# A change to a kernel

A Trainium2 kernel in raw Bass. Each change is traced through the code before it is run; then its result is given, and at the end why.

## The inputs

From the reference program:

~~~python
kernel_name = 'mk_conv_preact_d1_conv_nchw1024_r2_cbe761'
_drawn_inputs = setup_inputs
def setup_inputs(seed: int=0):
    np.random.seed(seed)
    _w = jnp.asarray
    def _rec_inputs():
        import jax
        import jax.numpy as jnp
        _gk = jax.random.key(seed)
        x = -8.268e-05 + 0.9999 * jax.random.normal(jax.random.fold_in(_gk, 1), (32, 512, 28, 28), jnp.float32)
        return x
    x = _rec_inputs()
    def _L0_conv_setup():
        import jax, jax.numpy as jnp
        import numpy as np
        GROUPS = 4
        WEIGHT_LEVELS = 16
        ACT_LEVELS = 16
        BN_EPS = 1e-05
        def ste_round(v):
            return v + jax.lax.stop_gradient(jnp.round(v) - v)
        key = jax.random.key(seed)
        k_x, k_w = jax.random.split(key)
        B, C, H, W = (32, 512, 28, 28)
        Cg = C // GROUPS
        x = jax.random.normal(k_x, (B, C, H, W), dtype=jnp.float32)
        weight = jax.random.normal(k_w, (C, Cg), dtype=jnp.float32) * 0.05
        return {'x': x, 'weight': weight, 'lW': jnp.float32(-0.15), 'uW': jnp.float32(0.15), 'lA': jnp.float32(-2.0), 'uA': jnp.float32(2.0), 'gamma': jnp.ones((C,), jnp.float32), 'beta': jnp.zeros((C,), jnp.float32), 'running_mean': jnp.zeros((C,), jnp.float32), 'running_var': jnp.ones((C,), jnp.float32)}
    _L0_conv_all = _L0_conv_setup()
    _L0_conv_in = {k: v for k, v in _L0_conv_all.items() if k in ('weight', 'lW', 'uW', 'lA', 'uA', 'gamma', 'beta', 'running_mean', 'running_var')}
    del _L0_conv_all
    return {'x': x, 'L0_conv_weight': _L0_conv_in['weight'], 'L0_conv_lW': _L0_conv_in['lW'], 'L0_conv_uW': _L0_conv_in['uW'], 'L0_conv_lA': _L0_conv_in['lA'], 'L0_conv_uA': _L0_conv_in['uA'], 'L0_conv_gamma': _L0_conv_in['gamma'], 'L0_conv_beta': _L0_conv_in['beta'], 'L0_conv_running_mean': _L0_conv_in['running_mean'], 'L0_conv_running_var': _L0_conv_in['running_var']}
def setup_inputs(seed=0):
    import zlib
    import numpy as np
    out = dict(_drawn_inputs(seed))
    spreads = {'L0_conv_gamma': (1.0, 0.2),
     'L0_conv_beta': (0.0, 0.28),
     'L0_conv_running_mean': (0.0, 0.271),
     'L0_conv_running_var': (1.0, 0.2)}
    factors = {}
    for name, (base, spread) in spreads.items():
        noise = np.random.default_rng([zlib.crc32(name.encode()), seed]).standard_normal(out[name].shape)
        drawn = base * np.exp(spread * noise) if base else spread * noise
        out[name] = jnp.asarray(drawn.astype(out[name].dtype))
    for name, factor in factors.items():
        out[name] = (out[name] * factor).astype(out[name].dtype)
    return out
~~~

## The kernel

This version passes the check below. Lines that stand in the diff are not repeated here, as marked.

~~~python
from contextlib import ExitStack
import concourse.bass as bass
from concourse import mybir
ALU = mybir.AluOpType
ACT = mybir.ActivationFunctionType
AXIS = mybir.AxisListType
F32 = mybir.dt.float32
BF16 = mybir.dt.bfloat16
I16 = mybir.dt.int16
P = 128
CONV_GROUPS = 4
NORM_GROUPS = 32
NORM_EPS = 1e-5
BN_EPS = 1e-5
LEVELS = 16
TOP = float(LEVELS - 1)
RING = 12
# ... lines 18 to 29 stand in the diff
    B, C, H, W = x.shape
    G = CONV_GROUPS
    HW = H * W
    HALF = HW // 2
    PER_NORM = C // NORM_GROUPS
# ... lines 35 to 42 stand in the diff
        return 2 if n == 0 else 3
    def affine_on_act(n):
        return 2 if n >= B - HELPED else 0
    def y_pool_until(n):
        return sum(G - affine_on_act(i) for i in range(n + 1))
    def y_act_until(n):
        return sum(affine_on_act(i) for i in range(n + 1))
    def q_act_until(n):
        return sum(quant_on_act(i) for i in range(n + 1))
    def q_pool_until(n):
        return sum(G - quant_on_act(i) for i in range(n + 1))
    def squares_until(u):
        return sum(2 * (G - stats_on_dve(i)) for i in range(u + 1))
    def squares_before(n):
# ... lines 57 to 64 stand in the diff
        def ps(name, shape, dtype):
            return ctx.enter_context(nc.psum_tensor(name, shape, dtype))
        def sem(name):
            return ctx.enter_context(nc.semaphore(name))
        images = sb("images", [P, RING, G, HW], F32)
# ... lines 70 to 96 stand in the diff
        bounds = cols[:, 4]
        w_rng = sb("w_rng", [P, 2], F32)
        a_rng = sb("a_rng", [P, 2], F32)
        bn = sb("bn", [P, 5, G], F32)
        floor = sb("floor", [P, G], F32)
        eps = sb("eps", [P, 2], F32)
        early = sb("early", [P, 1], F32)
        ident = sb("ident", [P, P], F32)
        avg = sb("avg", [P, P], F32)
        avg_one = sb("avg_one", [P, P], F32)
        avg_n = sb("avg_n", [P, P], F32)
        prod = ps("prod", [P, SETS, 2, 512], F32)
        mean_ps = ps("mean_ps", [P, 512], F32)
# ... lines 110 to 119 stand in the diff
        consts_done = sem("consts_done")
        cols_turned = sem("cols_turned")
        cols_done = sem("cols_done")
        ranges_done = sem("ranges_done")
        floor_done = sem("floor_done")
        w_scaled = sem("w_scaled")
        w_turned = sem("w_turned")
        w_ready = sem("w_ready")
        prep_step = sem("prep_step")
        consts_step = sem("consts_step")
        bn_done = sem("bn_done")
        bn_summed = sem("bn_summed")
        summed = sem("summed")
        squared = sem("squared")
        mean_done = sem("mean_done")
        gmean_done = sem("gmean_done")
        dev_step = sem("dev_step")
        dev_done = sem("dev_done")
        var_done = sem("var_done")
        std_done = sem("std_done")
        rough_done = sem("rough_done")
        coef_step = sem("coef_step")
        coef_done = sem("coef_done")
        q_act = sem("q_act")
        q_pool = sem("q_pool")
        capped = sem("capped")
        multiplied = sem("multiplied")
        y_pool = sem("y_pool")
        y_act = sem("y_act")
        final = sem("final")
# ... lines 150 to 184 stand in the diff
            act.dma_start(limit_row[:], limits).then_inc(limits_in, DMA)
# ... lines 186 to 192 stand in the diff
                if first or n < SINGLE:
# ... lines 194 to 237 stand in the diff
            def image_sums(n):
                for g in range(stats_on_dve(n // 2), G):
                    take_sum(n, g)
            def image_squares(n):
                for g in range(stats_on_dve(n // 2), G):
                    take_squares(n, g)
            def image_stats(n):
                image_sums(n)
                image_squares(n)
# ... lines 247 to 264 stand in the diff
                        image_sums(m)
                    if u < PAIRS:
                        deviation(u)
                    if m < B:
                        image_squares(m)
                    for g in range(G - affine_on_act(n + 1), G):
                        affine(n + 1, g)
                else:
                    for g in range(G - affine_on_act(n + 1), G):
                        affine(n + 1, g)
# ... lines 275 to 281 stand in the diff
            step = [0]
            def chained(ins):
                step[0] += 1
                ins.then_inc(consts_step, 1)
                pool.wait_ge(consts_step, step[0])
            nc.gpsimd.memset(eps[:, 0:1], NORM_EPS)
            nc.gpsimd.memset(eps[:, 1:2], 0.5 * NORM_EPS).then_inc(eps_done, 1)
            nc.gpsimd.memset(three_halves[:], 1.5)
            nc.gpsimd.memset(one_row[:], 1.0)
            nc.gpsimd.memset(coef_add[:, 0, 0], 0.0)
            nc.gpsimd.memset(coef_add[:, 0, 1], 1.0)
            nc.gpsimd.memset(coef_mul[:, 0, 1:2], 1.0)
            nc.gpsimd.memset(coef_mul[:, 1, 1:2], -1.0)
            nc.gpsimd.memset(minus_half[:], -0.5)
            nc.gpsimd.memset(ident[:], 0.0)
# ... lines 297 to 310 stand in the diff
            nc.gpsimd.tensor_scalar(bn[:, 3], bn[:, 2], 1.0 / (TOP * TOP), None, ALU.mult)
            chained(nc.gpsimd.tensor_tensor(bn[:, 4], bn[:, 2], cols[:, 2], ALU.mult))
            nc.gpsimd.tensor_tensor(floor[:], bn[:, 4], cols[:, 1], ALU.subtract).then_inc(floor_done, 1)
# ... lines 314 to 333 stand in the diff
                pool.wait_ge(coef_step, LINKS * u + k)
            def coefficients(u):
                par = u % 2
                pool.wait_ge(rough_done, u + 1)
                if u >= 2:
# ... lines 339 to 358 stand in the diff
                                        ALU.add).then_inc(y_pool, 1)
            def quantise(n):
                u, j = n // 2, n % 2
                if j == 0:
# ... lines 363 to 369 stand in the diff
                                            ALU.add).then_inc(q_pool, 1)
            deviations(0)
            pool.wait_ge(ranges_done, 1)
            coefficients(0)
            quantise(0)
            for n in range(-1, B - 1):
                mine = G - affine_on_act(n + 1)
                if n % 2 == 0 and (n + 2) // 2 < PAIRS:
                    coefficients((n + 2) // 2)
                for g in range(mine):
                    affine(n + 1, g)
                    if n % 2 and g == 0 and (n + 3) // 2 < PAIRS:
                        deviations((n + 3) // 2)
                if n + 2 < B:
                    quantise(n + 2)
        @block.vector
        def _(dve):
            step = [0]
            def chained(ins):
                step[0] += 1
                ins.then_inc(prep_step, 1)
                dve.wait_ge(prep_step, step[0])
            def half_stats(n, g, h):
                u, j = n // 2, n % 2
                if h == 0 and (g == 0 or n < SINGLE):
                    wait_image(dve, n, g)
                if (j, g, h) == (0, 0, 0) and u >= 2:
                    dve.wait_ge(dev_done, u - 1)
                two = stats[:, u % 2, j, g, 2 * h:2 * h + 2].rearrange("p s k -> p (s k)")
                nc.vector.bn_stats(two, images[:, n % RING, g, h * HALF:(h + 1) * HALF]).then_inc(bn_done, 1)
# ... lines 400 to 409 stand in the diff
                dve.wait_ge(q_act, q_act_until(n))
# ... lines 411 to 419 stand in the diff
            def image_stats(n):
                for g in range(stats_on_dve(n // 2)):
                    for h in range(2):
                        half_stats(n, g, h)
            def rough_rstd(u):
                dve.wait_ge(std_done, u + 1)
                nc.vector.reciprocal(rough[:], std[:]).then_inc(rough_done, 1)
# ... lines 427 to 434 stand in the diff
            chained(nc.vector.reciprocal(a_rng[:, 1:2], a_rng[:, 0:1]))
            nc.vector.tensor_scalar(coef_mul[:, 0, 0:1], a_rng[:, 1:2], TOP, None, ALU.mult)
            nc.vector.tensor_scalar(coef_mul[:, 1, 0:1], a_rng[:, 1:2], -TOP, None, ALU.mult)
            nc.vector.tensor_scalar(coef_add[:, 1, 0], a_rng[:, 1:2].to_broadcast([P, 2 * G]), bounds[:, 2:3], -TOP,
# ... lines 439 to 460 stand in the diff
            group_stats(2, 2)
            image_stats(3)
            sum_stats(1)
            cap(0)
            image_stats(4)
            for n in range(B):
                m = n + AHEAD
                finish(n, 0)
                finish(n, 1)
                if n == 0:
                    rough_rstd(1)
# ... lines 472 to 484 stand in the diff
                    rough_rstd((n + 3) // 2)
# ... lines 486 to 547 stand in the diff
            pe.wait_ge(w_ready, 1)
# ... lines 549 to 563 stand in the diff
    import numpy as np
    import concourse.bacc as bacc
    from concourse.bass_utils import run_bass_kernel_spmd
    nc = bacc.Bacc("TRN2", target_bir_lowering=False, num_devices=1)
    arrays = {
        "in_x": np.ascontiguousarray(inputs["x"]),
        "in_weight": np.ascontiguousarray(inputs["L0_conv_weight"]),
        "in_limits": np.stack([np.asarray(inputs[n]).reshape(1) for n in _LIMITS], axis=1),
        "in_channel_params": np.stack([np.asarray(inputs[n]) for n in _CHANNEL_PARAMS]),
    }
    args = [nc.dram_tensor(n, a.shape, mybir.dt.from_np(a.dtype), kind="ExternalInput").ap() for n, a in arrays.items()]
    args.append(nc.dram_tensor("out", arrays["in_x"].shape, F32, kind="ExternalOutput").ap())
    fused_norm_quantised_conv(nc, *args)
    result = run_bass_kernel_spmd(nc, [arrays], core_ids=[0])
    return result.results[0]["out"]
~~~

## The check

Each version is built for the chip and then run in the instruction-level simulator with its race detector on. The run must end, and the outputs must be finite and agree with the reference within bounds. A version can fail by a data race, a semaphore race, a deadlock, NaN or inf, wrong values, a read of memory that it has not written, or a refusal by the build. The simulator fills memory that was never written with NaN and refuses most reads of bytes that still belong to an earlier tile.

## Change 1, to the kernel above

~~~diff
--- before.py
+++ after.py
@@ -18,12 +18,12 @@
 PARTS = 3
 AHEAD = 5
 SINGLE = 2
-HELPED = 4
+HELPED = 3
 ACT_STORES = 30
 SETS = 3
-PSUM_SET = ((0, 2, 1, 2), (0, 1, 2, 1))
-SET_LAST_USED = (4, 3, 3, 2)
-BODY = 4
+PSUM_SET = ((0, 1, 2, 0), (1, 2, 0, 1))
+ORDER = (0, 2, 1, 3)
+BODY = 2
 SUBSETS = 4
 DMA = 16
 def fused_norm_quantised_conv(nc, x, weight, limits, channel_params, out):
@@ -35,8 +35,15 @@
     COUNT = HW // SUBSETS
     PAIRS = B // 2
     assert C == G * P and B % 2 == 0 and HALF <= nc.vector.BN_STATS_FMAX and HALF % 2 == 0
-    x_v = x.rearrange("b (g p) h w -> b p g (h w)", p=P)
-    out_v = out.rearrange("b (g p) h w -> b p g (h w)", p=P)
+    HP = P // 2
+    LOW, HIGH = slice(0, HP), slice(HP, P)
+    GROUPS = ((LOW, slice(0, G, G - 1)), (HIGH, slice(1, G - 1)))
+    def by_pairs(t):
+        return t.rearrange("b (g i t) h w -> b g i (t h w)", g=G, t=2)
+    x_v, out_v = by_pairs(x), by_pairs(out)
+    w_v = weight.rearrange("(g i t) c -> g i (t c)", g=G, t=2)
+    def pairs_of(tile):
+        return tile.rearrange("p (y t) f -> p y (t f)", t=2)
     def stats_on_dve(u):
         return 3 if u < 2 else 2
     def quant_on_act(n):
@@ -57,8 +64,8 @@
         return sum(G - stats_on_dve(i // 2) for i in range(n))
     def halves_until(u):
         return sum(4 * stats_on_dve(i) for i in range(u + 1))
-    def output_group(g):
-        return (g + G - 1) % G
+    def first_on_act(n):
+        return G - quant_on_act(n)
     with ExitStack() as ctx:
         def sb(name, shape, dtype):
             return ctx.enter_context(nc.sbuf_tensor(name, shape, dtype))
@@ -70,27 +77,31 @@
         levels = sb("levels", [P, 2, G, HW], I16)
         codes = sb("codes", [P, 2, G, HW], BF16)
         stats = sb("stats", [P, 2, 2, G, SUBSETS, 3], F32)
-        sums = sb("sums", [P, 2, 2, 2, G], F32)
+        sums = sb("sums", [P, 2, 2, G], F32)
         unused = sb("unused", [P, 2, HW], BF16)
-        gmean = sb("gmean", [P, 2, 2, G], F32)
+        gmean = sb("gmean", [P, 2, 2, 2], F32)
         dev = sb("dev", [P, 2, G, SUBSETS], F32)
-        dev2 = sb("dev2", [P, 2, G, SUBSETS], F32)
-        half_var = sb("half_var", [P, 2 * G], F32)
-        std = sb("std", [P, 2, G], F32)
-        rough = sb("rough", [P, 2, G], F32)
-        newt = sb("newt", [P, 3, 2 * G], F32)
-        three_halves = sb("three_halves", [P, 2 * G], F32)
+        dev2 = sb("dev2", [P, 2 * G, SUBSETS], F32)
+        dev2_half = sb("dev2_half", [P, 2 * G, SUBSETS // 2], F32)
+        dev2_sum = sb("dev2_sum", [P, 2, G], F32)
+        half_var = sb("half_var", [P, G], F32)
+        std = sb("std", [P, G], F32)
+        rough = sb("rough", [P, G], F32)
+        newt = sb("newt", [P, 3, G], F32)
+        three_halves = sb("three_halves", [P, G], F32)
         minus_half = sb("minus_half", [P, G], F32)
-        norm = sb("norm", [P, 2, 2 * G], F32)
-        scaled = sb("scaled", [P, 2, 2, 2 * G], F32)
+        norm = sb("norm", [P, 2, G], F32)
+        scaled = sb("scaled", [P, 2, 2, G], F32)
         coef = sb("coef", [P, 2, 2, 2, 2 * G], F32)
         coef_mul = sb("coef_mul", [P, 2, 2], F32)
         coef_add = sb("coef_add", [P, 2, 2, 2 * G], F32)
         w_raw = sb("w_raw", [P, G, P], F32)
         w_lev = sb("w_lev", [P, G, P], I16)
         w_rest = sb("w_rest", [P, G, P], F32)
-        w_t = sb("w_t", [P, PARTS, G, P], BF16)
+        w_t = sb("w_t", [P, PARTS, 2, 2, P], BF16)
+        w_sorted = w_raw[:].rearrange("p g (s y i) -> p (g s y i)", s=2, y=2).rearrange("p (t s y i) -> p t s y i", t=2, s=2, y=2)
         rows = sb("rows", [4 * G, P], F32)
+        rows_twice = sb("rows_twice", [4 * G, 2, 2, HP], F32)
         limit_row = sb("limit_row", [1, 4], F32)
         one_row = sb("one_row", [1, P], F32)
         cols = sb("cols", [P, 5, G], F32)
@@ -110,10 +121,12 @@
         var_ps = ps("var_ps", [P, 512], F32)
         prep_ps = prod[:, 0, 0].rearrange("p (g o) -> p g o", g=G)
         cols_ps = prod[:, 1, 0]
-        first_loaded = [[sem(f"first_loaded{n}_{g}") for g in range(G)] for n in range(SINGLE)]
+        w_parts = w_t[:].rearrange("p n t s o -> p n (t s) o")
+        first_loaded = [[sem(f"first_loaded{n}_{y}") for y in range(2)] for n in range(SINGLE)]
         x_loaded = [sem(f"x_loaded{j}") for j in range(RING)]
         stored = [sem(f"stored{j}") for j in range(RING)]
         rows_in = sem("rows_in")
+        rows_ready = sem("rows_ready")
         limits_in = sem("limits_in")
         weights_in = sem("weights_in")
         eps_done = sem("eps_done")
@@ -150,35 +163,46 @@
         block = ctx.enter_context(nc.Block())
         def wait_image(engine, n, g):
             if n < SINGLE:
-                engine.wait_ge(first_loaded[n][g], DMA)
+                engine.wait_ge(first_loaded[n][g // 2], 2 * DMA)
             else:
-                engine.wait_ge(x_loaded[n % RING], DMA * (n // RING + (1 if n % RING >= SINGLE else 0)))
+                engine.wait_ge(x_loaded[n % RING], 2 * DMA * (n // RING + (1 if n % RING >= SINGLE else 0)))
+        def store_image(engine, n):
+            engine.wait_ge(final, G * n + G)
+            for part, groups in GROUPS:
+                engine.dma_start(out_v[n, groups].rearrange("y i f -> i y f"),
+                                 pairs_of(images[part, n % RING])).then_inc(stored[n % RING], DMA)
         @block.sync
         def _(sync):
             for n in range(SINGLE):
-                for g in (0, G - 1, 1, 2):
-                    sync.dma_start(images[:, n, g], x_v[n][:, g]).then_inc(first_loaded[n][g], DMA)
+                for y in range(2):
+                    for part, groups in GROUPS:
+                        sync.dma_start(pairs_of(images[part, n])[:, y],
+                                       x_v[n, groups][y]).then_inc(first_loaded[n][y], DMA)
                 if n == 0:
-                    sync.dma_start(w_raw[:], weight.rearrange("(g o) i -> o g i", o=P)).then_inc(weights_in, DMA)
+                    for part, groups in GROUPS:
+                        sync.dma_start(pairs_of(w_raw[part]),
+                                       w_v[groups].rearrange("y i f -> i y f")).then_inc(weights_in, DMA)
             def load(n):
                 j = n % RING
                 if n >= RING:
-                    sync.wait_ge(stored[j], DMA * (n // RING))
-                sync.dma_start(images[:, j], x_v[n]).then_inc(x_loaded[j], DMA)
-            def store(n):
-                sync.wait_ge(final, G * n + G)
-                sync.dma_start(out_v[n], images[:, n % RING]).then_inc(stored[n % RING], DMA)
+                    sync.wait_ge(stored[j], 2 * DMA * (n // RING))
+                for part, groups in GROUPS:
+                    sync.dma_start(pairs_of(images[part, j]),
+                                   x_v[n, groups].rearrange("y i f -> i y f")).then_inc(x_loaded[j], DMA)
             for n in range(SINGLE, B):
                 load(n)
             for n in range(ACT_STORES, B - 1):
-                store(n)
-            for g in range(G):
-                o = output_group(g)
-                sync.wait_ge(final, G * (B - 1) + g + 1)
-                sync.dma_start(out_v[B - 1][:, o], images[:, (B - 1) % RING, o]).then_inc(stored[(B - 1) % RING], DMA)
+                store_image(sync, n)
+            j = (B - 1) % RING
+            for k in range(G):
+                y, t = ORDER[k] // 2, ORDER[k] % 2
+                sync.wait_ge(final, G * (B - 1) + k + 1)
+                for part, groups in GROUPS:
+                    sync.dma_start(out_v[B - 1, groups][y][:, t * HW:(t + 1) * HW],
+                                   images[part, j, ORDER[k]]).then_inc(stored[j], DMA)
             for j in range(RING):
                 stores = len(range(j, B, RING)) + (G - 1 if j == (B - 1) % RING else 0)
-                sync.wait_ge(stored[j], DMA * stores)
+                sync.wait_ge(stored[j], 2 * DMA * stores)
         @block.scalar
         def _(act):
             act.dma_start(rows[:], channel_params.rearrange("k (g p) -> (k g) p", p=P)).then_inc(rows_in, DMA)
@@ -186,7 +210,11 @@
             act.wait_ge(eps_done, 1)
             nc.scalar.activation(early[:], eps[:, 0:1], ACT.Sqrt, bias=eps[:, 1:2])
             act.wait_ge(cols_turned, 1)
-            nc.scalar.activation(cols[:], cols_ps[:, 0:5 * G], ACT.Identity).then_inc(cols_done, 1)
+            nc.scalar.activation(cols[:, 4], cols_ps[:, 8 * G:9 * G], ACT.Identity).then_inc(cols_done, 1)
+            for part, groups in GROUPS:
+                turned = cols_ps[part, 0:8 * G].rearrange("p (t k g) -> p k g t", t=2, k=4)
+                nc.scalar.activation(cols[part, 0:4].rearrange("p k (y t) -> p k y t", t=2), turned[:, :, groups],
+                                     ACT.Identity).then_inc(cols_done, 1)
             def take_sum(n, g):
                 u, j = n // 2, n % 2
                 first = g == stats_on_dve(u)
@@ -194,44 +222,45 @@
                     wait_image(act, n, g)
                 if first and n:
                     act.wait_ge(squared, squares_before(n))
-                if first and j == 0 and u >= 2:
-                    act.wait_ge(dev_done, u - 1)
-                    act.wait_ge(var_done, u - 1)
+                if first and j == 0 and u >= 1:
+                    act.wait_ge(dev_done, u)
                 nc.scalar.activation(unused[:, g % 2], images[:, n % RING, g], ACT.Identity, scale=1.0 / HW,
-                                     accum_out=sums[:, u % 2, 0, j, g:g + 1]).then_inc(summed, 1)
+                                     accum_out=sums[:, 0, j, g:g + 1]).then_inc(summed, 1)
             def take_squares(n, g):
                 u, j = n // 2, n % 2
                 act.wait_ge(summed, squares_before(n) + g - stats_on_dve(u) + 1)
+                if g == stats_on_dve(u) and j == 0 and u >= 1:
+                    act.wait_ge(var_done, u)
                 nc.scalar.activation(unused[:, g % 2], images[:, n % RING, g], ACT.Square, scale=-1.0,
-                                     bias=sums[:, u % 2, 0, j, g:g + 1],
-                                     accum_out=sums[:, u % 2, 1, j, g:g + 1]).then_inc(squared, 1)
+                                     bias=sums[:, 0, j, g:g + 1],
+                                     accum_out=sums[:, 1, j, g:g + 1]).then_inc(squared, 1)
             def copy_mean(u):
                 act.wait_ge(mean_done, u + 1)
                 if u >= 2:
                     act.wait_ge(coef_done, u - 1)
-                nc.scalar.activation(gmean[:, u % 2], mean_ps[:, 0:2 * G], ACT.Identity).then_inc(gmean_done, 1)
+                nc.scalar.activation(gmean[:, u % 2], mean_ps[:, 0:G], ACT.Identity).then_inc(gmean_done, 1)
             def deviation(u):
                 act.wait_ge(var_done, u + 1)
                 if u >= 1:
                     act.wait_ge(coef_done, u)
-                nc.scalar.activation(half_var[:], var_ps[:, 0:2 * G], ACT.Identity, bias=eps[:, 1:2], scale=0.5)
-                nc.scalar.activation(std[:], var_ps[:, 0:2 * G], ACT.Sqrt, bias=eps[:, 0:1]).then_inc(std_done, 1)
+                nc.scalar.activation(half_var[:], var_ps[:, 0:G], ACT.Identity, bias=eps[:, 1:2], scale=0.5)
+                nc.scalar.activation(std[:], var_ps[:, 0:G], ACT.Sqrt, bias=eps[:, 0:1]).then_inc(std_done, 1)
             def store(n):
                 if 0 <= n < ACT_STORES:
-                    act.wait_ge(final, G * n + G)
-                    act.dma_start(out_v[n], images[:, n % RING]).then_inc(stored[n % RING], DMA)
+                    store_image(act, n)
             def quantise(n, g):
                 u, j = n // 2, n % 2
-                if g == 0 and j == 0:
+                first = g == first_on_act(n)
+                if first and j == 0:
                     act.wait_ge(coef_done, u + 1)
-                if g == 0 and n >= 2:
+                if first and n >= 2:
                     act.wait_ge(capped, n - 1)
                 nc.scalar.activation(levels[:, n % 2, g], images[:, n % RING, g], ACT.Relu,
                                      bias=coef[:, u % 2, 1, 0, G * j + g:G * j + g + 1],
                                      scale=coef[:, u % 2, 0, 0, G * j + g:G * j + g + 1]).then_inc(q_act, 1)
             def affine(n, g):
-                u, j, o = n // 2, n % 2, output_group(g)
-                act.wait_ge(q_act, q_act_until(n - 1) + o + 1)
+                u, j, o = n // 2, n % 2, ORDER[g]
+                act.wait_ge(q_act, q_act_until(n - 1) + o - first_on_act(n) + 1)
                 here = images[:, n % RING, o]
                 nc.scalar.activation(here, here, ACT.Identity, bias=coef[:, u % 2, 1, 1, G * j + o:G * j + o + 1],
                                      scale=coef[:, u % 2, 0, 1, G * j + o:G * j + o + 1]).then_inc(y_act, 1)
@@ -247,18 +276,19 @@
             image_stats(0)
             image_stats(1)
             copy_mean(0)
-            image_stats(2)
+            image_sums(2)
             deviation(0)
+            image_squares(2)
             image_stats(3)
-            for g in range(quant_on_act(0)):
+            for g in range(first_on_act(0), G):
                 quantise(0, g)
             for n in range(-1, B - 1):
                 m = n + AHEAD
                 if n % 2:
                     u = (n + 3) // 2
-                    for g in range(quant_on_act(n + 2) if n + 2 < B else 0):
+                    for g in range(first_on_act(n + 2), G if n + 2 < B else 0):
                         quantise(n + 2, g)
-                        if g == 0 and u < PAIRS:
+                        if g == first_on_act(n + 2) and u < PAIRS:
                             copy_mean(u)
                     store(n - 1)
                     if m < B:
@@ -275,7 +305,7 @@
                     if m < B:
                         image_stats(m)
                     store(n - 1)
-                    for g in range(quant_on_act(n + 2) if n + 2 < B else 0):
+                    for g in range(first_on_act(n + 2), G if n + 2 < B else 0):
                         quantise(n + 2, g)
         @block.gpsimd
         def _(pool):
@@ -297,14 +327,15 @@
             chained(nc.gpsimd.memset(avg_one[:], 1.0 / PER_NORM))
             nc.gpsimd.affine_select(out=ident[:], in_=ident[:], compare_op=ALU.not_equal, fill=1.0, base=0,
                                     pattern=[[-1, P]], channel_multiplier=1)
-            blocks = avg_one[:].rearrange("p (b c) -> p b c", c=PER_NORM)
+            SPAN = PER_NORM // 2
+            blocks = avg_one[:].rearrange("p (b c) -> p b c", c=SPAN)
             chained(nc.gpsimd.affine_select(out=blocks, in_=blocks, compare_op=ALU.is_ge, fill=0.0, base=0,
-                                            pattern=[[-PER_NORM, P // PER_NORM], [0, PER_NORM]], channel_multiplier=1))
-            chained(nc.gpsimd.affine_select(out=blocks, in_=blocks, compare_op=ALU.is_ge, fill=0.0, base=PER_NORM - 1,
-                                            pattern=[[PER_NORM, P // PER_NORM], [0, PER_NORM]], channel_multiplier=-1))
+                                            pattern=[[-SPAN, P // SPAN], [0, SPAN]], channel_multiplier=1))
+            chained(nc.gpsimd.affine_select(out=blocks, in_=blocks, compare_op=ALU.is_ge, fill=0.0, base=SPAN - 1,
+                                            pattern=[[SPAN, P // SPAN], [0, SPAN]], channel_multiplier=-1))
             nc.gpsimd.tensor_scalar(avg[:], avg_one[:], 1.0 / SUBSETS, None, ALU.mult)
             nc.gpsimd.tensor_scalar(avg_n[:], avg_one[:], 1.0 / HW, None, ALU.mult).then_inc(consts_done, 1)
-            pool.wait_ge(cols_done, 1)
+            pool.wait_ge(cols_done, 3)
             chained(nc.gpsimd.tensor_scalar(bn[:, 0], cols[:, 3], BN_EPS, None, ALU.add))
             chained(nc.gpsimd.tensor_tensor(bn[:, 1], bn[:, 0], minus_half[:], ALU.pow))
             chained(nc.gpsimd.tensor_tensor(bn[:, 2], bn[:, 1], cols[:, 0], ALU.mult))
@@ -314,20 +345,27 @@
             nc.gpsimd.tensor_tensor(coef_add[:, 1, 1].rearrange("p (j g) -> p j g", j=2),
                                     cols[:, 1].unsqueeze(1).to_broadcast([P, 2, G]),
                                     bn[:, 4].unsqueeze(1).to_broadcast([P, 2, G]), ALU.subtract)
+            FOLDS = 3
+            def folded(u, k, ins):
+                ins.then_inc(dev_step, 1)
+                pool.wait_ge(dev_step, FOLDS * u + k)
             def deviations(u):
                 k, par = stats_on_dve(u), u % 2
                 pool.wait_ge(gmean_done, u + 1)
                 if u >= 1:
                     pool.wait_ge(var_done, u)
-                mean = gmean[:, par].unsqueeze(3)
-                nc.gpsimd.tensor_tensor(dev[:, :, 0:k], stats[:, par, :, 0:k, :, 1],
-                                        mean[:, :, 0:k].to_broadcast([P, 2, k, SUBSETS]), ALU.subtract)
-                own = sums[:, par, 0].unsqueeze(3)
-                nc.gpsimd.tensor_tensor(dev[:, :, k:G], own[:, :, k:G].to_broadcast([P, 2, G - k, SUBSETS]),
-                                        mean[:, :, k:G].to_broadcast([P, 2, G - k, SUBSETS]),
-                                        ALU.subtract).then_inc(dev_step, 1)
-                pool.wait_ge(dev_step, u + 1)
-                nc.gpsimd.tensor_tensor(dev2[:], dev[:], dev[:], ALU.mult).then_inc(dev_done, 1)
+                def mean(y, slots):
+                    return gmean[:, par, :, y:y + 1].unsqueeze(3).to_broadcast([P, 2, slots, SUBSETS])
+                nc.gpsimd.tensor_tensor(dev[:, :, 0:2], stats[:, par, :, 0:2, :, 1], mean(0, 2), ALU.subtract)
+                if k > 2:
+                    nc.gpsimd.tensor_tensor(dev[:, :, 2:k], stats[:, par, :, 2:k, :, 1], mean(1, k - 2), ALU.subtract)
+                own = sums[:, 0, :, k:G].unsqueeze(3).to_broadcast([P, 2, G - k, SUBSETS])
+                folded(u, 1, nc.gpsimd.tensor_tensor(dev[:, :, k:G], own, mean(1, G - k), ALU.subtract))
+                dev_ = dev[:].rearrange("p j g s -> p (j g) s")
+                folded(u, 2, nc.gpsimd.tensor_tensor(dev2[:], dev_, dev_, ALU.mult))
+                folded(u, 3, nc.gpsimd.tensor_tensor(dev2_half[:], dev2[:, :, 0:2], dev2[:, :, 2:4], ALU.add))
+                nc.gpsimd.tensor_tensor(dev2_sum[:].rearrange("p j g -> p (j g)"), dev2_half[:, :, 0], dev2_half[:, :, 1],
+                                        ALU.add).then_inc(dev_done, 1)
             LINKS = 6
             def linked(u, k, ins):
                 ins.then_inc(coef_step, 1)
@@ -339,20 +377,23 @@
                     pool.wait_ge(q_act, q_act_until(2 * u - 3))
                     if y_act_until(2 * u - 3):
                         pool.wait_ge(y_act, y_act_until(2 * u - 3))
-                rough_ = rough[:].rearrange("p j g -> p (j g)")
+                rough_ = rough[:]
                 linked(u, 1, nc.gpsimd.tensor_tensor(newt[:, 0], rough_, rough_, ALU.mult))
                 linked(u, 2, nc.gpsimd.tensor_tensor(newt[:, 1], newt[:, 0], half_var[:], ALU.mult))
                 linked(u, 3, nc.gpsimd.tensor_tensor(newt[:, 2], three_halves[:], newt[:, 1], ALU.subtract))
                 linked(u, 4, nc.gpsimd.tensor_tensor(norm[:, 0], newt[:, 2], rough_, ALU.mult))
                 linked(u, 5, nc.gpsimd.tensor_tensor(norm[:, 1], gmean[:, par].rearrange("p j g -> p (j g)"), norm[:, 0],
                                                      ALU.mult))
-                linked(u, 6, nc.gpsimd.tensor_tensor(scaled[:], norm[:].unsqueeze(2).to_broadcast([P, 2, 2, 2 * G]),
-                                                     coef_mul[:].unsqueeze(3).to_broadcast([P, 2, 2, 2 * G]), ALU.mult))
-                nc.gpsimd.tensor_tensor(coef[:, par], scaled[:], coef_add[:], ALU.add).then_inc(coef_done, 1)
+                linked(u, 6, nc.gpsimd.tensor_tensor(scaled[:], norm[:].unsqueeze(2).to_broadcast([P, 2, 2, G]),
+                                                     coef_mul[:].unsqueeze(3).to_broadcast([P, 2, 2, G]), ALU.mult))
+                both = scaled[:].rearrange("p a b c -> p (a b c)").unsqueeze(2).to_broadcast([P, 4 * G, 2])
+                nc.gpsimd.tensor_tensor(coef[:, par].rearrange("p a b (c t) -> p (a b c) t", t=2), both,
+                                        coef_add[:].rearrange("p a b (c t) -> p (a b c) t", t=2),
+                                        ALU.add).then_inc(coef_done, 1)
             def affine(n, g):
-                u, j, o = n // 2, n % 2, output_group(g)
-                if o < quant_on_act(n):
-                    pool.wait_ge(q_act, (q_act_until(n - 1) if n else 0) + o + 1)
+                u, j, o = n // 2, n % 2, ORDER[g]
+                if o >= first_on_act(n):
+                    pool.wait_ge(q_act, (q_act_until(n - 1) if n else 0) + o - first_on_act(n) + 1)
                 here = images[:, n % RING, o]
                 nc.gpsimd.tensor_scalar(here, here, coef[:, u % 2, 0, 1, G * j + o:G * j + o + 1],
                                         coef[:, u % 2, 1, 1, G * j + o:G * j + o + 1], ALU.mult,
@@ -363,7 +404,7 @@
                     pool.wait_ge(coef_done, u + 1)
                 if n >= 2:
                     pool.wait_ge(capped, n - 1)
-                for g in range(quant_on_act(n), G):
+                for g in range(first_on_act(n)):
                     nc.gpsimd.tensor_scalar(levels[:, n % 2, g], images[:, n % RING, g],
                                             coef[:, u % 2, 0, 0, G * j + g:G * j + g + 1],
                                             coef[:, u % 2, 1, 0, G * j + g:G * j + g + 1], ALU.mult,
@@ -400,10 +441,10 @@
             def sum_stats(u):
                 k, par = stats_on_dve(u), u % 2
                 dve.wait_ge(bn_done, halves_until(u))
-                if u >= 2:
-                    dve.wait_ge(var_done, u - 1)
+                if u >= 1:
+                    dve.wait_ge(var_done, u)
                 for what in range(2):
-                    done = nc.vector.tensor_reduce(sums[:, par, what, :, 0:k], stats[:, par, :, 0:k, :, what + 1],
+                    done = nc.vector.tensor_reduce(sums[:, what, :, 0:k], stats[:, par, :, 0:k, :, what + 1],
                                                    AXIS.X, ALU.add)
                 done.then_inc(bn_summed, 1)
             def cap(n):
@@ -411,9 +452,9 @@
                 dve.wait_ge(q_pool, q_pool_until(n))
                 nc.vector.tensor_scalar(codes[:, n % 2], levels[:, n % 2], 0.0, TOP, ALU.max, ALU.min).then_inc(capped, 1)
             def finish(n, g):
-                o = output_group(g)
-                k = G * n + g
-                dve.wait_ge(multiplied, k + 1)
+                o = ORDER[g]
+                if g % 2 == 0:
+                    dve.wait_ge(multiplied, 2 * n + g // 2 + 1)
                 two = images[:, n % RING, o].rearrange("p (h f) -> p h f", h=2)
                 nc.vector.scalar_tensor_tensor(out=two, in0=prod[:, PSUM_SET[n % 2][g], :, 0:HALF], scalar=floor[:, o:o + 1],
                                                in1=two, op0=ALU.max, op1=ALU.add).then_inc(final, 1)
@@ -427,8 +468,11 @@
             def group_stats(n, g):
                 half_stats(n, g, 0)
                 half_stats(n, g, 1)
+            dve.wait_ge(rows_in, DMA)
+            nc.vector.tensor_copy(rows_twice[:], rows[:].rearrange("r (i t) -> r t i", t=2).unsqueeze(2)
+                                  .to_broadcast([4 * G, 2, 2, HP])).then_inc(rows_ready, 1)
             group_stats(0, 0)
-            dve.wait_ge(cols_done, 1)
+            dve.wait_ge(cols_done, 3)
             nc.vector.tensor_tensor(w_rng[:, 0:1], bounds[:, 1:2], bounds[:, 0:1], ALU.subtract)
             chained(nc.vector.tensor_tensor(a_rng[:, 0:1], bounds[:, 3:4], bounds[:, 2:3], ALU.subtract))
             nc.vector.reciprocal(w_rng[:, 1:2], w_rng[:, 0:1])
@@ -439,22 +483,23 @@
                                     ALU.mult, ALU.mult).then_inc(ranges_done, 1)
             group_stats(0, 1)
             group_stats(0, 2)
-            dve.wait_ge(weights_in, DMA)
+            dve.wait_ge(weights_in, 2 * DMA)
             chained(nc.vector.tensor_scalar(w_rest[:], w_raw[:], bounds[:, 0:1], w_rng[:, 1:2], ALU.subtract, ALU.mult))
             chained(nc.vector.tensor_scalar(w_rest[:], w_rest[:], 0.0, 1.0, ALU.max, ALU.min))
             chained(nc.vector.tensor_scalar(w_lev[:], w_rest[:], TOP, None, ALU.mult))
             chained(nc.vector.tensor_scalar(w_rest[:], w_lev[:], 2.0, -TOP, ALU.mult, ALU.add))
             dve.wait_ge(floor_done, 1)
             for g in range(G):
-                done = nc.vector.tensor_scalar(w_raw[:, g], w_rest[:, g], bn[:, 3, g:g + 1], None, ALU.mult)
+                done = nc.vector.tensor_scalar(w_sorted[:, g % 2, :, 1 - g // 2], w_rest[:, g].rearrange("p (i s) -> p s i", s=2),
+                                               bn[:, 3, g:g + 1], None, ALU.mult)
             done.then_inc(w_scaled, 1)
             image_stats(1)
             sum_stats(0)
             dve.wait_ge(w_turned, 1)
-            chained(nc.vector.tensor_copy(w_t[:, 0], prep_ps))
-            chained(nc.vector.tensor_tensor(w_rest[:], prep_ps, w_t[:, 0], ALU.subtract))
-            chained(nc.vector.tensor_copy(w_t[:, 1], w_rest[:]))
-            nc.vector.tensor_tensor(w_t[:, 2], w_rest[:], w_t[:, 1], ALU.subtract).then_inc(w_ready, 1)
+            chained(nc.vector.tensor_copy(w_parts[:, 0], prep_ps))
+            chained(nc.vector.tensor_tensor(w_rest[:], prep_ps, w_parts[:, 0], ALU.subtract))
+            chained(nc.vector.tensor_copy(w_parts[:, 1], w_rest[:]))
+            nc.vector.tensor_tensor(w_parts[:, 2], w_rest[:], w_parts[:, 1], ALU.subtract).then_inc(w_ready, 1)
             group_stats(2, 0)
             group_stats(2, 1)
             rough_rstd(0)
@@ -472,13 +517,10 @@
                 if n + 1 < B:
                     cap(n + 1)
                 finish(n, 2)
-                if m < B:
-                    half_stats(m, 0, 0)
                 finish(n, 3)
                 if m < B:
-                    half_stats(m, 0, 1)
-                    half_stats(m, 1, 0)
-                    half_stats(m, 1, 1)
+                    group_stats(m, 0)
+                    group_stats(m, 1)
                     if m % 2 == 1:
                         sum_stats(m // 2)
                 if n % 2 == 1 and (n + 3) // 2 < PAIRS:
@@ -486,62 +528,77 @@
         @block.tensor
         def _(pe):
             pe.wait_ge(consts_done, 1)
-            pe.wait_ge(rows_in, DMA)
-            nc.tensor.transpose(cols_ps[:, 0:4 * G], rows[:], ident[0:4 * G, 0:4 * G])
+            pe.wait_ge(rows_ready, 1)
+            for t in range(2):
+                nc.tensor.transpose(cols_ps[:, 4 * G * t:4 * G * (t + 1)], rows_twice[:, t].rearrange("r d i -> r (d i)"),
+                                    ident[0:4 * G, 0:4 * G])
             pe.wait_ge(limits_in, DMA)
-            nc.tensor.matmul(cols_ps[:, 4 * G:5 * G], one_row[:], limit_row[:], start=True,
+            nc.tensor.matmul(cols_ps[:, 8 * G:9 * G], one_row[:], limit_row[:], start=True,
                              stop=True).then_inc(cols_turned, 1)
-            def average_means(t, v):
-                k, par = stats_on_dve(v), v % 2
-                u = BODY // 2 * t + v
+            def average_means(trip, v):
+                k, u = stats_on_dve(v), trip + v
                 pe.wait_ge(bn_summed, u + 1)
-                pe.wait_ge(squared, squares_until(v) + t * (squares_until(v + BODY // 2) - squares_until(v)))
+                pe.wait_ge(squared, squares_until(v) + trip * (squares_until(v + 1) - squares_until(v)))
                 if v >= 1:
                     pe.wait_ge(gmean_done, u)
+                mean = mean_ps[:, 0:G].rearrange("p (j y) -> p j y", y=2)
+                for y in range(2):
+                    for t in range(2):
+                        q = 2 * y + t
+                        done = nc.tensor.matmul(mean[:, :, y], avg[:] if q < k else avg_one[:], sums[:, 0, :, q],
+                                                start=(t == 0), stop=(t == 1))
+                done.then_inc(mean_done, 1)
+            def average_deviations(trip, v):
+                u = trip + v
+                pe.wait_ge(dev_done, u + 1)
+                if v >= 1:
                     pe.wait_ge(std_done, u)
-                mean = mean_ps[:, 0:2 * G].rearrange("p (j g) -> p j g", g=G)
-                nc.tensor.matmul(mean[:, :, 0:k], avg[:], sums[:, par, 0, :, 0:k], start=True, stop=True)
-                nc.tensor.matmul(mean[:, :, k:G], avg_one[:], sums[:, par, 0, :, k:G], start=True,
-                                 stop=True).then_inc(mean_done, 1)
-                nc.tensor.matmul(var_ps[:, 0:2 * G], avg_n[:], sums[:, par, 1], start=True, stop=False)
-            def average_deviations(t, v):
-                pe.wait_ge(dev_done, BODY // 2 * t + v + 1)
-                var = var_ps[:, 0:2 * G].rearrange("p (j g) -> p j g", g=G)
-                for s in range(SUBSETS):
-                    done = nc.tensor.matmul(var, avg[:], dev2[:, :, :, s], start=False, stop=(s == SUBSETS - 1))
+                var = var_ps[:, 0:G].rearrange("p (j y) -> p j y", y=2)
+                for t in range(2):
+                    squares = sums[:, 1].rearrange("p j (y t) -> p j y t", t=2)
+                    spread = dev2_sum[:].rearrange("p j (y t) -> p j y t", t=2)
+                    nc.tensor.matmul(var, avg_n[:], squares[:, :, :, t], start=(t == 0), stop=False)
+                    done = nc.tensor.matmul(var, avg[:], spread[:, :, :, t], start=False, stop=(t == 1))
                 done.then_inc(var_done, 1)
-            def wait_affine(n, i, g):
+            def after_wait():
+                nc.tensor.matmul(mean_ps[:, 256:257], w_t[:, 0, 0, 0], w_t[:, 0, 0, 0, 0:1], start=True, stop=True)
+            def wait_affines(n, i, t):
                 if i < B - HELPED:
-                    pe.wait_ge(y_pool, G * n + g + 1)
-                elif g < G - affine_on_act(i):
-                    pe.wait_ge(y_pool, y_pool_until(i - 1) + g + 1)
+                    pe.wait_ge(y_pool, G * n + 2 * t + 2)
+                elif t == 0:
+                    pe.wait_ge(y_pool, y_pool_until(i - 1) + 2)
                 else:
-                    pe.wait_ge(y_act, y_act_until(i - 1) + g - (G - affine_on_act(i)) + 1)
-            def multiply(t, i, g):
-                n = BODY * t + i
-                if g == 0:
+                    pe.wait_ge(y_act, y_act_until(i))
+            def multiply(trip, i, t):
+                n, sets = BODY * trip + i, PSUM_SET[i % 2][2 * t:2 * t + 2]
+                if t == 0:
                     pe.wait_ge(capped, n + 1)
-                if G * i + g >= SET_LAST_USED[g]:
-                    pe.wait_ge(final, G * n + g - SET_LAST_USED[g] + 1)
+                if i > 0 or t == 1:
+                    pe.wait_ge(final, G * n + 1 if t == 1 else G * n - i % 2)
+                after_wait()
                 for part in range(PARTS):
-                    for h in range(2):
-                        if (part, h) == (PARTS - 1, 1):
-                            wait_affine(n, i, g)
-                        done = nc.tensor.matmul(prod[:, PSUM_SET[i % 2][g], h, 0:HALF], w_t[:, part, output_group(g)],
-                                                codes[:, i % 2, g, h * HALF:(h + 1) * HALF],
-                                                start=(part == 0), stop=(part == PARTS - 1))
+                    for s in range(2):
+                        for h in range(2):
+                            if (part, s, h) == (PARTS - 1, 1, 1):
+                                wait_affines(n, i, t)
+                                after_wait()
+                            for y, inputs in ((0, HIGH), (1, LOW)):
+                                for c, outputs in enumerate((LOW, HIGH)):
+                                    done = nc.tensor.matmul(prod[outputs, sets[y], h, 0:HALF], w_t[inputs, part, t, s, outputs],
+                                                            codes[inputs, i % 2, 2 * c + s, h * HALF:(h + 1) * HALF],
+                                                            start=(part == 0 and s == 0), stop=(part == PARTS - 1 and s == 1))
                 done.then_inc(multiplied, 1)
-            def image_products(t, i, more):
+            def image_products(trip, i, more):
                 if more and i % 2 == 0:
-                    average_deviations(t, (i + 2) // 2)
-                for g in range(G - 1):
-                    multiply(t, i, g)
+                    average_deviations(trip, (i + 2) // 2)
+                multiply(trip, i, 0)
                 if more and i % 2 == 1:
-                    average_means(t, (i + 3) // 2)
-                multiply(t, i, G - 1)
+                    average_means(trip, (i + 3) // 2)
+                multiply(trip, i, 1)
             pe.wait_ge(w_scaled, 1)
-            for g in range(G):
-                turned = nc.tensor.transpose(prep_ps[:, g], w_raw[:, g], ident[:])
+            for t in range(2):
+                for s in range(2):
+                    turned = nc.tensor.transpose(prep_ps[:, 2 * t + s], w_sorted[:, t, s].rearrange("p y i -> p (y i)"), ident[:])
             turned.then_inc(w_turned, 1)
             average_means(0, 0)
             average_deviations(0, 0)
@@ -549,15 +606,14 @@
             average_means(0, 1)
             multiply(0, 0, 0)
             average_deviations(0, 1)
-            for g in range(1, G):
-                multiply(0, 0, g)
-            chained_images = B - 8
+            multiply(0, 0, 1)
+            chained_images = B - 4
             assert chained_images % BODY == 0 and chained_images < B - HELPED
-            with pe.Fori(0, chained_images // BODY) as t:
+            with pe.Fori(0, chained_images // BODY) as trip:
                 for i in range(1, 1 + BODY):
-                    image_products(t, i, True)
+                    image_products(trip, i, True)
             for n in range(1 + chained_images, B):
-                image_products(0, n, (n + 2) // 2 < PAIRS if n % 2 == 0 else (n + 3) // 2 < PAIRS)
+                image_products(0, n, False)
 _LIMITS = ["L0_conv_lW", "L0_conv_uW", "L0_conv_lA", "L0_conv_uA"]
 _CHANNEL_PARAMS = ["L0_conv_gamma", "L0_conv_beta", "L0_conv_running_mean", "L0_conv_running_var"]
 def kernel(**inputs):
~~~

### Trace

**1. Hunks in order.**
- Constants: HELPED 3, `PSUM_SET = ((0, 1, 2, 0), (1, 2, 0, 1))`, `ORDER = (0, 2, 1, 3)`, BODY 2.
- Layout: channel = 128g + 2i + t. LOW partitions hold groups 0 and 3, HIGH hold 1 and 2, slot = 2y + t.
- Buffers: `sums` becomes single; gmean, std, rough, newt, norm and scaled shrink. New are dev2_half, dev2_sum, rows_twice and the aliases `w_sorted` over `w_raw` and `w_parts` over `w_t`.
- DMAs: two per load or store, with waits in multiples of 2*DMA.
- ACT: `cols` in three copies, new sums waits, quantise of the upper slots.
- Pool: 8-partition averaging blocks, folded deviations, coef expansion.
- DVE: rows_twice, weight sorting, finish order.
- PE: halved matmuls, `after_wait` into `mean_ps[:, 256:257]`, new final and affine waits, Fori over 14 trips.

**2. DMA counts.** `first_loaded[n][y]` gets two DMAs and is waited at 32. `x_loaded[j]` rises by 32 per image: for n=14, j=2, the wait is 32*(1+1)=64, both loads in full. For n=12, j=0, it is 32. A reload waits `stored[j]` at 32*(n//RING). The last image has four store pairs, so the tail wait for j=7 is 2*16*(3-1... ) and needs its count formed: `range(7, 32, 12)` gives 7, 19, 31, so 3+3=6 pairs, 192. ACT issues two pairs and sync four: equal. Every wait demands the full count, so partial completions cannot satisfy it.

**3. Does the convolution keep its group mapping?** The old code sends input group g to output g-1 mod 4. New y=0 takes HIGH inputs: LOW output group 0 from `codes` slots 0+s (group 1), HIGH output group 1 from slots 2+s (group 2). y=1 takes LOW inputs: group 3 from group 0, group 2 from group 3. All four agree. Weights are written at `w_sorted[:, g % 2, :, 1 - g // 2]`, so y=0 lands in the upper half after the transpose, matching `w_t[inputs, part, t, s, outputs]`. `w_raw` is overwritten only after the chained reads of it, and 2*2*2*64=512 fits the alias.

**4. Parameters.** rows_twice is r,t,d,i. Two transposes fill cols_ps 0:32 and the limits 32:36. `turned` is k,g,t, and the group slice gives k,y,t. Each of three ACT copies increments `cols_done`, waited at 3. `rows_ready` orders the DVE write before PE. The step-3 slice 0:4 picks groups 0 and 3: right.

**5. Statistics.** A norm group is 16 channels, now 8 partitions by two t. SPAN is 8, the factor stays 1/16, and the two t matmuls accumulate. The y=1 start clears only bits; finished y=0 data stays. For u=0, k=3: q=2 uses `avg`, q=3 `avg_one`. dev2_sum adds four subsets and `avg` holds 1/64: right. In coef, `(c t)` index is 4j+2y+t, the slot order.

**6. Single `sums`.** Can u=2 overwrite u=1 too early? ACT sums wait `dev_done` 2, which follows Pool's `own` read and, through gmean, PE's mean read. ACT squares wait `var_done` 2. DVE `sum_stats(2)` waits `var_done` 2. These cover slot 2 passing from DVE to ACT. dev2_sum is protected by Pool's wait on `var_done` u.

**7. Start and deadlock.** ACT `image_sums(2)` needs `dev_done` 1, which needs gmean 1, already copied. `average_means(0,1)` needs four squares, from images 0 to 3. `multiply(0,0,0)` needs y_pool 2; Pool's `deviations(1)` sits between its two affines and needs `copy_mean(1)`, which follows `average_means(0,1)`. `average_deviations(0,1)` then has dev_done 2 and std_done 1, so ACT's `deviation(1)` proceeds. Middle trip, n=13: means of pair 8 need sum_stats(8), done in DVE's trip 12 after PE started image 12's deviations. No cycle appears.

**8. PSUM sets.** Even n, t=0 uses sets 0,1, last used by n-1 at g=2,3: wait 4n. t=1 uses 2,0: wait 4n+1. Odd n, t=0 uses 1,2, last at n-1 g=1,2: wait 4n-1. t=1 uses 0,1: 4n and 4n+1, wait 4n+1. All match. Row halves write different sets in one pass; LOW and HIGH outputs share a bank in different quadrants. The Trainium skill's page on PSUM forbids different row tiles in one bank at once; `sets[y]` keeps them apart, and a set changes row half only after `final`.

**9. Loop end.** i=2, trip 13 is n=28, `average_deviations` u=15; n=27 had means u=15. Images 29 to 31 need no statistics. Image 29 waits y_pool 118 and y_act 2; Pool does slots 0,2 and ACT slots 1,3. `affine(29)` on ACT for o=1 waits its first quantise, o=3 its third.

**10. Does `after_wait` conflict?** Its operand w_t follows `w_ready`. Its column 256 lies outside columns 0:4, and it never sits inside an open mean group, so the cleared bits do no harm. But byte 1024 is in the same 2 KiB bank that `copy_mean` reads. After `average_means(trip, 2)`, `multiply(i, 1)` calls it with no gmean_done wait between. The PSUM page calls a simultaneous write and read of one bank and quadrant a collision, columns aside. No bytes are shared, so values survive in a byte-level model. A failure requires the two to meet in time or a bank-level ordering test. The ACT copy is four columns and the PE write one column, so both are brief.

**11. Legality and space.** Half matmuls start at partitions 0 and 64, with 392 columns in a bank. The growth in SBUF is about 1 KiB of small tiles, offset by smaller ones. Last matmul increments `multiplied`; matmuls complete in program order by the TensorE page, covering both halves.

**12. Weighing.** Step 2's sum is 32*6=192. Mapping, counts, buffers and order close. The one open place is the bank shared by `after_wait` and `copy_mean`, a possible bank conflict and not a certain one. The riskiest data access, reuse of single `sums`, is closed by `act.wait_ge(dev_done, u)` and the var_done waits. A pass is the likelier forecast, with B next.

Verdict before the run: it passes the check (chance of passing: 62 in 100).

### Result

The version failed with a data race.

~~~text
PsumBankConflict: PSUM bank conflict (core 0): Activation READ(mean_ps) and the earlier PE WRITE(mean_ps) both use PSUM bank 6, partitions 0-31, and nothing orders them: the earlier instruction is PE instruction #20 and engine Activation is only synchronized with PE instructions through #19.
Prior Instruction I-2167 :  PE Matmult wait:S[capped]>=1 out=[dt.float32@mean_ps_set+256:[[512, 128], [1, 1]]] in=[dt.bfloat16@w_t_set:[[1536, 128], [1, 1]], dt.bfloat16@w_t_set:[[1536, 128], [1, 128]]] start_tensor_calc=True stop_tensor_calc=True tile_size=(128, 128) tile_position=(0, 0) 
Current Instruction I-210 : ACT Activation wait:S[mean_done]>=2 out=[dt.float32@gmean_set+4:[[8, 128], [1, 4]]] in=[dt.float32@mean_ps_set:[[512, 128], [1, 4]], 0, 1, 0] func=ActivationFunctionType.Identity  update:S[gmean_done]++1
~~~

## Trying a fix

Step 10 found it: the earlier PE write at `mean_ps` offset 256 is the `after_wait` matmul, and the Activation read, waiting for `mean_done` 2, is `copy_mean(1)`. Both use bank 6. The dummy write needs a bank that the PE owns at both calls.

~~~diff
--- before.py
+++ after.py
@@ -561,6 +561,7 @@
                     done = nc.tensor.matmul(var, avg[:], spread[:, :, :, t], start=False, stop=(t == 1))
                 done.then_inc(var_done, 1)
-            def after_wait():
-                nc.tensor.matmul(mean_ps[:, 256:257], w_t[:, 0, 0, 0], w_t[:, 0, 0, 0, 0:1], start=True, stop=True)
+            def after_wait(own):
+                nc.tensor.matmul(prod[LOW, own, 0, 448:449], w_t[HIGH, 0, 0, 0, LOW], w_t[HIGH, 0, 0, 0, 0:1],
+                                 start=True, stop=True)
             def wait_affines(n, i, t):
                 if i < B - HELPED:
@@ -576,5 +577,5 @@
                 if i > 0 or t == 1:
                     pe.wait_ge(final, G * n + 1 if t == 1 else G * n - i % 2)
-                after_wait()
+                after_wait(sets[0])
                 for part in range(PARTS):
                     for s in range(2):
@@ -582,5 +583,5 @@
                             if (part, s, h) == (PARTS - 1, 1, 1):
                                 wait_affines(n, i, t)
-                                after_wait()
+                                after_wait(sets[0])
                             for y, inputs in ((0, HIGH), (1, LOW)):
                                 for c, outputs in enumerate((LOW, HIGH)):
~~~

At the first call `final` has freed `sets[0]`; at the second its h=0 sums are complete and DVE still waits for `multiplied`, so cleared bits lose nothing. Column 448 lies past the 392 used, and the dummy takes the row half of the y=0 products. No semaphore count or space changes. The remaining risks are a stricter rule on writing into a closed group's bank, and a fault elsewhere that the first stop hid. Chance of passing: 77 in 100.

The patched version passed the check.

The run confirms that the moved dummy write passes the check; the patched version was not run on a chip. It cures the fault, adds no wait and keeps both dummies and the loop. It gives up only the dummy's full size: it now uses 64 rows and 64 columns of the array in place of 128 and 128. One statement is false at the first image: "At the first call `final` has freed `sets[0]`". `multiply(0, 0, 0)` waits for no `final`; there `w_ready` follows the last reads of `prep_ps`.

## Why change 1 failed

The deciding rule, from the Trainium skill's page on PSUM, goes by bank and quadrant: two engines need an order between their accesses even at disjoint columns. An order that only makes the read follow the mean matmuls does not make it follow a later PE write.

Before the change PE had no dummy write. The remaining writer of `mean_ps`, `average_means`, has `pe.wait_ge(gmean_done, u)` for v >= 1, so it cannot start before the previous copy has ended.

A chip can be harmed if the accesses meet: the same page reports `PSUM_COLLISION` and wrong data for colliding reads. Whether these two short accesses meet on a chip is not run.

The trace in hindsight. Step 10 found the unordered pair, then let it go: "No bytes are shared, so values survive in a byte-level model." It made failure depend on the two meeting in time "or a bank-level ordering test" and left that test open, although its own PSUM page guards by bank and quadrant. Absence of an ordering wait was enough.

It also named only `multiply(i, 1)` in the loop. The first meeting is in step 7's prologue, which traced `multiply(0,0,0)` for deadlock without its dummy write. There the second `after_wait` is safe: `y_pool` 2 follows Pool's `deviations(1)`, which waits for `gmean_done` 2. The first call has no such chain, since `capped` 1 does not depend on `copy_mean(1)`. The printed program order shows this.

Step 12 carried the mistake into a pass forecast. Step 8's ownership of the sets holds, and it is what lets the patched version place the dummy write in `sets[0]`.

To carry over. When a change adds a dummy matmul into a PSUM bank that another engine reads, check at every call, the first one included, that the read and the dummy write are ordered, one way or the other, wherever they share a bank and a quadrant, whatever columns each touches.
